# A change to a kernel

A Trainium2 kernel in Tile for eight cores. Each change is traced through the code before it is run; then its result is given, and at the end why.

## The inputs

From the reference program:

~~~python
kernel_name = 'mk_adj_resnorm_d2_adj_256_c4acf1'
~~~

The reference program's inputs, by name, type and shape, before any split over the cores:

~~~text
x: bfloat16 [128, 128, 256]
adj: bfloat16 [128, 128, 128]
L0_gnn_w_se: bfloat16 [3, 256]
L0_gnn_b_se: bfloat16 [3]
L0_gnn_conv1_w: bfloat16 [256, 256, 1]
L0_gnn_bn1_g: bfloat16 [256]
L0_gnn_bn1_b: bfloat16 [256]
L0_gnn_bn1_m: bfloat16 [256]
L0_gnn_bn1_v: bfloat16 [256]
L0_gnn_conv2_w: bfloat16 [256, 256, 17]
L0_gnn_bn2_g: bfloat16 [256]
L0_gnn_bn2_b: bfloat16 [256]
L0_gnn_bn2_m: bfloat16 [256]
L0_gnn_bn2_v: bfloat16 [256]
L0_gnn_w_msg: bfloat16 [256, 256]
L0_gnn_b_msg: bfloat16 [256]
L0_gnn_w_ih: bfloat16 [768, 512]
L0_gnn_b_ih: bfloat16 [768]
L0_gnn_w_hh: bfloat16 [768, 256]
L0_gnn_b_hh: bfloat16 [768]
L1_gnn_weight: bfloat16 [256, 256]
L1_gnn_bias: bfloat16 [256]
~~~

## The kernel

This version passes the check below. Parts that the changes do not touch are left out, as marked.

~~~python
import concourse.bass as bass
import concourse.tile as tile
from concourse import mybir
BF = mybir.dt.bfloat16
F32 = mybir.dt.float32
AF = mybir.ActivationFunctionType
OP = mybir.AluOpType
EPS = 1e-5
LV = 2
Q = 1 << LV
MB = 128 // Q
PADM = 8 // Q
M = MB + 2 * PADM
NB = 16
GB = 4
NG = NB // GB
GROUPS = [(b, 2) for b in range(0, 16, 2)] + [(14, 1), (15, 1)]
TAPS = 17
NBASE = 2 * (TAPS + 1)
NSUM = 2 * 20
def bitrev(v):
    r = 0
    for _ in range(LV):
        r = (r << 1) | (v & 1)
        v >>= 1
    return r
def input_shard_spec():
    a = ("core_a", "core_b", "hbm")
    return {"x": (a, None, None), "adj": (a, None, None), "L0_gnn_conv2_w": (a, None, None),
            "L0_gnn_w_msg": (a, None), "L0_gnn_w_ih": (a, None), "L0_gnn_w_hh": (a, None)}
def fir_leaves(taps, phases, sub, depth):
    if depth == 0:
        return [(taps, phases[0])]
    a, b = taps[0::2], taps[1::2]
    s = [t | (b[i] if i < len(b) else frozenset()) for i, t in enumerate(a)]
    e, o = phases[0::2], phases[1::2]
    ze = e[1:] + [(e[0][0], e[0][1] + 1)]
    d0 = lambda: [sub(u, v) for u, v in zip(e, o)]
    d2 = lambda: [sub(u, v) for u, v in zip(ze, o)]
    return (fir_leaves(a, d0(), sub, depth - 1) + fir_leaves(s, o, sub, depth - 1)
            + fir_leaves(b, d2(), sub, depth - 1))
def kernel(tc, ins, outs):
    nc = tc.nc
    V, G, A, T = nc.vector, nc.gpsimd, nc.scalar, nc.tensor
    ins = {k: v[tuple(slice(None) for _ in v.shape)] for k, v in ins.items()}
    out = outs[0][:, :, :]
    x, adj = ins["x"], ins["adj"]
    groups = [list(range(8))]
    from contextlib import ExitStack
    with ExitStack() as es:
        cp = es.enter_context(tc.tile_pool(name="const", bufs=1))
        wk = es.enter_context(tc.tile_pool(name="work", bufs=2))
        w1 = es.enter_context(tc.tile_pool(name="work1", bufs=1))
        big = es.enter_context(tc.tile_pool(name="big", bufs=1))
        pcv = es.enter_context(tc.tile_pool(name="pcv", bufs=3, space=bass.MemoryType.PSUM))
        pm = es.enter_context(tc.tile_pool(name="pm", bufs=5, space=bass.MemoryType.PSUM))
        def bank(name):
            return pm.tile([128, 512], F32, name=name, tag="mm")
        def bankb(name):
            return pm.tile([128, 1024], BF, name=name, tag="mm")
        xs = [big.tile([128, GB, 256], BF, name=f"xs{g}", offset=17408 + 2048 * g) for g in range(NG)]
        adjn = cp.tile([128, NB, 128], BF, name="adjn")
        w1n = cp.tile([128, 2, 256], BF, name="w1n")
        w2n = big.tile([32, 256 * TAPS], BF, name="w2n", offset=0)
        gn = big.tile([96, 768], BF, name="gn", offset=8704)
        wmn = big.tile([32, 256], BF, name="wmn", offset=10240)
        wBs = big.tile([128, 32, NBASE], BF, name="wBs", offset=10752)
        wSs = big.tile([128, 32, NSUM], BF, name="wSs", offset=13056)
        wGs = big.tile([128, 96, 6], BF, name="wGs", offset=15616)
        wB = cp.tile([128, 256, NBASE], BF, name="wB")
        wS = cp.tile([128, 256, NSUM], BF, name="wS")
        wG = cp.tile([128, 768, 6], BF, name="wG")
        wL = cp.tile([128, 2, 256], BF, name="wL")
        wsen = cp.tile([3, 256], BF, name="wsen")
        rowsA = cp.tile([8, 128], BF, name="rowsA")
        rowsB = cp.tile([20, 128], BF, name="rowsB")
        bmsg = cp.tile([128, 256], BF, name="bmsg")
        bL = cp.tile([128, 256], BF, name="bL")
        bse = cp.tile([128, 3], BF, name="bse")
        S, C = nc.sync, nc.scalar
        RB = cp.tile([128, NG, 512], BF, name="RB")
        ident = cp.tile([128, 128], BF, name="ident")
        rowof = {}
        def ldrows(q, tile_, names, base):
            r = 0
            for nm in names:
                t = ins["L0_gnn_" + nm]
                n = t.shape[0] // 128
                rowof[nm] = base + r
                q.dma_start(out=tile_[r:r + n, :], in_=t.rearrange("(t p) -> t p", p=128))
                r += n
        def ldx(g):
            S.dma_start(out=xs[g][:], in_=x[GB * g:GB * g + GB].rearrange("b n d -> n b d"))
        def load_first():
            S.dma_start(out=w2n[:], in_=ins["L0_gnn_conv2_w"].rearrange("o i k -> o (i k)"))
            C.dma_start(out=wmn[:], in_=ins["L0_gnn_w_msg"])
            ldx(0)
            C.dma_start(out=w1n[:], in_=ins["L0_gnn_conv1_w"].rearrange("(t p) i k -> p t (i k)", p=128))
            ldx(1)
            C.dma_start(out=wsen[:], in_=ins["L0_gnn_w_se"])
            ldx(2)
            C.dma_start(out=bse[:], in_=ins["L0_gnn_b_se"].unsqueeze(0).to_broadcast([128, 3]))
            ldx(3)
            C.dma_start(out=bmsg[:], in_=ins["L0_gnn_b_msg"].unsqueeze(0).to_broadcast([128, 256]))
        def load_rows():
            ldrows(G, rowsA, ("bn1_v", "bn1_g", "bn1_m", "bn1_b"), 0)
            ldrows(G, rowsB, ("bn2_v", "bn2_g", "bn2_m", "bn2_b", "b_ih", "b_hh"), 8)
        def late_loads():
            S.dma_start(out=adjn[:], in_=adj.rearrange("b n m -> n b m"))
            S.dma_start(out=gn[:, 0:512], in_=ins["L0_gnn_w_ih"])
            S.dma_start(out=gn[:, 512:768], in_=ins["L0_gnn_w_hh"])
            S.dma_start(out=bhnr[:], in_=ins["L0_gnn_b_hh"].unsqueeze(0)[:, 512:768])
            S.dma_start(out=wL[:], in_=ins["L1_gnn_weight"].rearrange("(t p) o -> p t o", p=128))
            S.dma_start(out=bL[:], in_=ins["L1_gnn_bias"].unsqueeze(0).to_broadcast([128, 256]))
        perm = cp.tile([128, 128], BF, name="perm")
        invp = cp.tile([128, 128], BF, name="invp")
        def stage_const0():
            V.memset(RB[:, NG - 1], 0.0)
            V.memset(ident[:], 1.0)
            G.affine_select(out=ident[:], in_=ident[:], compare_op=OP.is_equal, fill=0.0, base=0,
                            pattern=[[-1, 128]], channel_multiplier=1)
            for q in range(Q):
                V.tensor_copy(perm[:].rearrange("p (q m) -> p q m", m=MB)[:, q], ident[:, bitrev(q)::Q])
        mhalf = cp.tile([128, 8], F32, name="mhalf")
        hp = cp.tile([128, 2, Q, NB, M], BF, name="hp")
        ones = cp.tile([128, 128], BF, name="ones")
        row1 = cp.tile([1, 128], BF, name="row1")
        def stage_const1():
            V.memset(ones[:], 1.0 / 256)
            V.memset(row1[:], 1.0)
            V.memset(ones2[:], 1.0)
            V.memset(mhalf[:], -0.5)
            for kt in range(2):
                v = hp[:, kt].rearrange("p q b m -> p (q b) m")
                V.memset(v[:, :, 0:PADM], 0.0)
                V.memset(v[:, :, PADM + MB:M], 0.0)
            V.memset(tabL[:], 0.0)
            V.memset(tabR[:], 0.0)
            V.memset(tabL[:, :, 14:16], -1.0)
            V.memset(tabR[:, :, 12:14], 1.0)
        vec = cp.tile([128, 28], F32, name="vec")
        sc = {k: (cp.tile([128, 2], F32, name="scale" + k), cp.tile([128, 2], F32, name="bias" + k)) for k in "12"}
        brz = cp.tile([128, 4], F32, name="brz")
        bhnr = cp.tile([1, 256], BF, name="bhnr")
        ones2 = cp.tile([1, 256], BF, name="ones2")
        def vc(nm, n=2, off=0):
            return vec[:, rowof[nm] + off:rowof[nm] + off + n]
        def stage_vec(k):
            rows, r0, n = ((rowsA, 0, 8), (rowsB, 8, 20))[k == "2"]
            pv = bankb("pv")
            T.transpose(pv[:, 0:n], rows[:], ident[0:n, 0:n])
            V.tensor_copy(vec[:, r0:r0 + n], pv[:, 0:n])
            s_, b_ = sc[k]
            V.tensor_scalar(s_[:], vc(f"bn{k}_v"), EPS, None, OP.add)
            G.tensor_tensor(s_[:], s_[:], mhalf[:, 0:2], OP.pow)
            V.tensor_tensor(s_[:], s_[:], vc(f"bn{k}_g"), OP.mult)
            V.tensor_tensor(b_[:], s_[:], vc(f"bn{k}_m"), OP.mult)
            V.tensor_tensor(b_[:], vc(f"bn{k}_b"), b_[:], OP.subtract)
            if k == "2":
                V.tensor_tensor(brz[:], vc("b_ih", 4), vc("b_hh", 4), OP.add)
                V.tensor_scalar(brz[:, 0:2], brz[:, 0:2], 0.5, None, OP.mult)
                V.tensor_scalar(brz[:, 2:4], brz[:, 2:4], -0.5, None, OP.mult)
        evac_ctr = [0]
        def evac(o, i):
            evac_ctr[0] += 1
            if evac_ctr[0] % 2:
                A.copy(o, i)
            else:
                V.tensor_copy(o, i)
        def wtrans(dst, nat, n_ot, n_kt):
            for kt in range(n_kt):
                for o0 in range(0, n_ot, 8):
                    n = min(8, n_ot - o0)
                    p = bankb("wt")
                    for j in range(n):
                        T.transpose(p[:, 128 * j:128 * j + 128], nat[:, o0 + j, 128 * kt:128 * kt + 128], ident[:])
                    evac(dst[:, kt, 128 * o0:128 * (o0 + n)], p[:, 0:128 * n])
        w1T = cp.tile([128, 2, 256], BF, name="w1T")
        wseT = cp.tile([128, 2, 4], BF, name="wseT")
        def gather(dst, src, sem):
            gc[0].remote_dma_broadcast_einops(dst, src, remote_sem=sem, repeat="R p f -> S p R f")
        wBv, wSv, wGv = [w[:].rearrange("p (r o) s -> p r (o s)", r=8) for w in (wB, wS, wG)]
        gc = [None]
        def landed(dst, k):
            gc[0].wait_inc(gc[0].sems[k], 16, acquire=[dst])
        def stage_pack():
            for kt in range(2):
                p = bankb("wt")
                nat = w2n[:].rearrange("p (i k) -> p i k", k=TAPS)
                for k in range(TAPS):
                    T.transpose(p[:, 32 * k:32 * k + 32], nat[:, 128 * kt:128 * kt + 128, k], ident[0:32, 0:32])
                T.transpose(p[:, 32 * TAPS:32 * TAPS + 32], wmn[:, 128 * kt:128 * kt + 128], ident[0:32, 0:32])
                pk = p[:, 0:32 * (TAPS + 1)].rearrange("p (k o) -> p o k", o=32)
                dst = wBs[:, :, kt * (TAPS + 1):(kt + 1) * (TAPS + 1)]
                if kt:
                    A.copy(dst, pk)
                else:
                    V.tensor_copy(dst, pk)
            gather(wBv, wBs[:].rearrange("p o s -> p (o s)"), gc[0].sems[0])
        def stage_sums():
            W = wBs[:].rearrange("p o (t k) -> p o t k", t=2)
            D = wSs[:].rearrange("p o (t k) -> p o t k", t=2)
            V.tensor_tensor(D[:, :, :, 0:8], W[:, :, :, 0:16:2], W[:, :, :, 1:16:2], OP.add)
            V.tensor_tensor(D[:, :, :, 8:12], W[:, :, :, 0:16:4], W[:, :, :, 2:16:4], OP.add)
            V.tensor_tensor(D[:, :, :, 12:16], W[:, :, :, 1:16:4], W[:, :, :, 3:16:4], OP.add)
            V.tensor_tensor(D[:, :, :, 16:20], D[:, :, :, 0:8:2], D[:, :, :, 1:8:2], OP.add)
            gather(wSv, wSs[:].rearrange("p o s -> p (o s)"), gc[0].sems[1])
        def stage_packg():
            p = bankb("wt")
            for kt in range(6):
                T.transpose(p[:, 96 * kt:96 * kt + 96], gn[:, 128 * kt:128 * kt + 128], ident[0:96, 0:96])
            evac(wGs[:], p[:, 0:576].rearrange("p (k o) -> p o k", o=96))
            gather(wGv, wGs[:].rearrange("p o s -> p (o s)"), gc[0].sems[2])
        def stage_warm(n):
            p = bank("warm")
            for _ in range(n):
                T.matmul(p[:], lhsT=RB[:, NG - 1, 0:128], rhs=RB[:, NG - 1], start=True, stop=True)
        def stage_inv():
            pi_ = bankb("pinv")
            T.transpose(pi_[:, 0:128], perm[:], ident[:])
            V.tensor_copy(invp[:], pi_[:, 0:128])
        def stage_wse():
            pse = bankb("pse")
            for kt in range(2):
                T.transpose(pse[:, 4 * kt:4 * kt + 3], wsen[:, 128 * kt:128 * kt + 128], ident[0:3, 0:3])
            V.tensor_copy(wseT[:, :, 0:3], pse[:, 0:8].rearrange("p (k c) -> p k c", c=4)[:, :, 0:3])
        xT = cp.tile([128, 2, NB * 128], BF, name="xT")
        adjT = cp.tile([128, NB, 128], BF, name="adjT")
        nmpT = big.tile([128, 2, NB * 128], BF, name="nmpT", offset=25600)
        tabL = cp.tile([128, NB, 32], BF, name="tabL")
        tabR = cp.tile([128, NB, 32], BF, name="tabR")
        def stage_x(g):
            p = bankb("px")
            for kt in range(2):
                for b in range(GB):
                    T.transpose(p[:, 512 * kt + 128 * b:512 * kt + 128 * b + 128],
                                xs[g][:, b, 128 * kt:128 * kt + 128], perm[:])
            sl = slice(512 * g, 512 * g + 512)
            V.tensor_copy(xT[:, :, sl], p[:].rearrange("p (k c) -> p k c", k=2))
        def stage_c1(g):
            sl = slice(512 * g, 512 * g + 512)
            for ot in range(2):
                p = bank("pc1")
                for kt in range(2):
                    T.matmul(p[:], lhsT=w1T[:, kt, 128 * ot:128 * ot + 128], rhs=xT[:, kt, sl],
                             start=(kt == 0), stop=(kt == 1))
                A.activation(hp[:, ot, :, GB * g:GB * g + GB, PADM:PADM + MB].rearrange("p q b m -> p b q m"),
                             p[:].rearrange("p (b q m) -> p b q m", q=Q, b=GB), AF.Relu,
                             bias=sc["1"][1][:, ot:ot + 1], scale=sc["1"][0][:, ot:ot + 1])
        def stage_s():
            ps = bank("ps")
            for b in range(NB):
                for kt in range(2):
                    T.matmul(ps[:, 4 * b:4 * b + 3], lhsT=xT[:, kt, 128 * b:128 * b + 128], rhs=wseT[:, kt, 0:3],
                             start=(kt == 0), stop=(kt == 1))
            s = w1.tile([128, NB, 3], F32, name="s")
            s2 = w1.tile([128, NB, 3], F32, name="s2")
            sq = w1.tile([128, NB, 1], F32, name="sq")
            V.tensor_tensor(s[:], ps[:, 0:4 * NB].rearrange("p (b c) -> p b c", c=4)[:, :, 0:3],
                            bse[:].unsqueeze(1).to_broadcast([128, NB, 3]), OP.add)
            tl, tr = tabL[:], tabR[:]
            V.tensor_copy(tr[:, :, 0:3], s[:])
            V.tensor_tensor(tr[:, :, 6:9], s[:], tr[:, :, 0:3], OP.subtract)
            V.tensor_copy(tr[:, :, 3:6], tr[:, :, 0:3])
            V.tensor_copy(tr[:, :, 9:12], tr[:, :, 6:9])
            for c, o in ((0, 0), (3, 6), (6, 0), (9, 6)):
                V.tensor_scalar(tl[:, :, c:c + 3], tr[:, :, o:o + 3], 2.0, None, OP.mult)
            V.tensor_tensor(s2[:], s[:], s[:], OP.mult)
            V.tensor_tensor(sq[:], s2[:, :, 0:1], s2[:, :, 1:2], OP.add)
            V.tensor_tensor(sq[:], sq[:], s2[:, :, 2:3], OP.add)
            V.tensor_copy(tr[:, :, 14:15], sq[:])
            V.tensor_tensor(tr[:, :, 15:16], sq[:], tr[:, :, 14:15], OP.subtract)
            V.tensor_scalar(tl[:, :, 12:14], tr[:, :, 14:16], -1.0, None, OP.mult)
        at = cp.tile([128, NB, 128], BF, name="at")
        msg = big.tile([128, NB, 256], BF, name="msg", offset=17408)
        LT = cp.tile([128, NG, 128], BF, name="LT")
        apall = big.tile([128, NB, Q, MB], BF, name="apall", offset=25600)
        def stage_adj(g):
            bs = slice(GB * g, GB * g + GB)
            ap_ = apall[:, bs]
            src = adjn[:, bs].rearrange("p b (m a c) -> p b a c m", a=2, c=2)
            for c in range(2):
                G.tensor_copy(ap_.rearrange("p b (c a) m -> p b c a m", c=2)[:, :, c], src[:, :, :, c])
            p = bankb("pa")
            for b in range(GB):
                T.transpose(p[:, 128 * b:128 * b + 128], ap_[:, b].rearrange("p q m -> p (q m)"), ident[:])
            A.copy(adjT[:, bs].rearrange("p b n -> p (b n)"), p[:, 0:512])
        def stage_tab():
            pt = bankb("pt")
            for g in range(NG):
                bs = slice(GB * g, GB * g + GB)
                T.transpose(pt[:, 128 * g:128 * g + 128], tabL[:, bs].rearrange("p b c -> p (b c)"), ident[:])
                T.transpose(pt[:, 512 + 128 * g:640 + 128 * g], tabR[:, bs].rearrange("p b c -> p (b c)"), invp[:])
            V.tensor_copy(LT[:].rearrange("p g m -> p (g m)"), pt[:, 0:512])
            for b in range(GB):
                (A.copy if b % 2 else V.tensor_copy)(RB[32 * b:32 * b + 32, :, 128 * b:128 * b + 128],
                       pt[32 * b:32 * b + 32, 512:1024].rearrange("p (g n) -> p g n", g=NG))
        def stage_dist(g):
            pd = bank("pd")
            T.matmul(pd[:], lhsT=LT[:, g], rhs=RB[:, g], start=True, stop=True)
            ex = wk.tile([128, 512], BF, name="ex")
            A.activation(ex[:], pd[:], AF.Exp)
            bs = slice(GB * g, GB * g + GB)
            (G if g > 1 else V).tensor_tensor(at[:, bs].rearrange("p b n -> p (b n)"), ex[:],
                            adjT[:, bs].rearrange("p b n -> p (b n)"), OP.mult)
        def stage_msg(g):
            bs = slice(GB * g, GB * g + GB)
            for h in range(GB // 2):
                p = bank("pm_")
                b0 = GB * g + 2 * h
                for b2 in range(2):
                    o = p[:, 256 * b2:256 * b2 + 256]
                    for kt in range(2):
                        T.matmul(o, lhsT=xT[:, kt, 128 * (b0 + b2):128 * (b0 + b2 + 1)],
                                 rhs=wB[:, :, kt * (TAPS + 1) + TAPS], start=(kt == 0), stop=(kt == 1 and not g % 2))
                    if g % 2:
                        T.matmul(o, lhsT=row1[:], rhs=bmsg[0:1, :], start=False, stop=True)
                if g % 2:
                    A.activation(msg[:, b0:b0 + 2].rearrange("p b d -> p (b d)"), p[:], AF.Relu)
                else:
                    V.tensor_tensor(msg[:, b0:b0 + 2], p[:].rearrange("p (b d) -> p b d", b=2),
                                    bmsg[:].unsqueeze(1).to_broadcast([128, 2, 256]), OP.add)
            if not g % 2:
                V.tensor_scalar(msg[:, bs], msg[:, bs], 0.0, None, OP.max)
        def stage_nmp(g):
            for dt in range(2):
                p = bank("pn")
                for b in range(GB):
                    T.matmul(p[:, 128 * b:128 * b + 128], lhsT=msg[:, GB * g + b, 128 * dt:128 * dt + 128],
                             rhs=at[:, GB * g + b].rearrange("p (m h j) -> p j h m", h=2, j=2), start=True, stop=True)
                evac(nmpT[:, dt, 512 * g:512 * g + 512], p[:])
        slots = {}
        def add_slot(s):
            slots[s] = len(slots)
        for k in range(TAPS):
            add_slot(frozenset([k]))
# ... lines 337 to 344 left out
        def tapw(tap, kt, ot):
            i = slots[tap]
            o = slice(128 * ot, 128 * ot + 128)
            return wB[:, o, kt * (TAPS + 1) + i] if i < TAPS else wS[:, o, kt * 20 + i - TAPS]
        sig = []
        def stage_pre(b0, nb):
            cache = {}
            n = [0]
            def ap(view):
                t, sh = view
                return t, sh
            def sub(u, v):
                key = (u, v)
                if key in cache:
                    return cache[key]
                (ku, su), (kv, sv) = u, v
                lu, lv = lens[ku] - su, lens[kv] - sv
                ln = min(lu, lv)
                sig.append(wk.tile([128, 2, nb, M], BF, name=f"sig{n[0]}"))
                k = ("s", len(sig) - 1)
                lens[k] = ln
                n[0] += 1
                (G if b0 and n[0] % 3 == 0 else V).tensor_tensor(
                    src(k)[:, :, :, 0:ln], src(ku)[:, :, :, su:su + ln], src(kv)[:, :, :, sv:sv + ln], OP.subtract)
                cache[key] = (k, 0)
                return cache[key]
            lens = {("h", p): M for p in range(Q)}
            def src(k):
                if k[0] == "h":
                    return hp[:, :, bitrev(k[1]), b0:b0 + nb, :]
                return sig[k[1]][:]
            lv = fir_leaves([frozenset([k]) for k in range(TAPS)], [(("h", p), 0) for p in range(Q)], sub, LV)
            return [(taps, lambda kt, i, k=k, sh=sh: src(k)[:, kt, :, sh + i:sh + i + MB])
                    for taps, (k, sh) in lv]
        xcT = {}
        cst = {}
        BASE = [(0, 0), (0, 2), (2, 0), (2, 2)]
        REST = [(0, 1), (2, 1), (1, 0), (1, 2), (1, 1)]
        def stage_conv(g, ot, leaves, part=None, mid=None):
            b0, nb = GB * g, GB
            W_, LW = 128 * nb, nb * MB
            cs = slice(128 * b0, 128 * b0 + W_)
            if part != "rest":
                if ot == 0:
                    xcT[g] = wk.tile([128, 2, W_], BF, name="xc")
                cst[g, ot] = (wk.tile([128, 3, LW], F32, name="m1"), wk.tile([128, 3, 2, LW], BF, name="u"),
                              {j: pcv.tile([128, 512], F32, name="pc") for j in (0, 2, 1)})
            xc = xcT[g]
            m1, u, pcs = cst[g, ot]
            order = {"base": BASE, "rest": REST}.get(part, [(a_, b_) for a_ in (0, 2, 1) for b_ in (0, 2, 1)])
            for j1, j2 in order:
                pc = pcs[j1]
                taps, view = leaves[3 * j1 + j2]
                o = pc[:, LW * j2:LW * j2 + LW].rearrange("p (b m) -> p b m", m=MB)
                mm = [(i, kt) for kt in range(2) for i in range(len(taps))]
                for c, (i, kt) in enumerate(mm):
                    T.matmul(o, lhsT=tapw(taps[i], kt, ot),
                             rhs=view(kt, i), start=(c == 0), stop=(c == len(mm) - 1))
                if j2 != 1:
                    continue
                A.copy(m1[:, j1], pc[:, LW:2 * LW])
                pj = pc[:, 0:4 * LW].rearrange("p (h c) -> p h c", c=2 * LW)[:, :, 0:LW]
                V.tensor_tensor(u[:, j1], pj, m1[:, j1].unsqueeze(1).to_broadcast([128, 2, LW]), OP.add)
            if part == "base":
                return
            if mid:
                mid()
            v = wk.tile([128, W_], BF, name="v")
            vv = v[:].rearrange("p (b q m) -> p q b m", q=Q, m=MB)
            uv = u[:].rearrange("p a h (b m) -> p (a h) b m", m=MB)
            V.tensor_tensor(vv, uv[:, 0:4], uv[:, 2:6], OP.add)
            v2 = wk.tile([128, W_], BF, name="v2")
            V.scalar_tensor_tensor(v2[:], v[:], sc["2"][0][:, ot:ot + 1], xT[:, ot, cs], OP.mult, OP.add)
            A.activation(xc[:, ot], v2[:], AF.Relu, bias=sc["2"][1][:, ot:ot + 1])
        yT_t = {}
        gst = {}
        def stage_gate(g):
            b0, nb = GROUPS[g]
            W_ = 128 * nb
            cs = slice(128 * b0, 128 * b0 + W_)
            def mm(p, c0, parts):
                ks = []
                if "h" in parts:
                    ks += [(4 + kt, xT[:, kt, cs]) for kt in range(2)]
                if "i" in parts:
                    ks += [(2 + kt, nmpT[:, kt, cs]) for kt in range(2)]
                    ks += [(kt, xcT[b0 // GB][:, kt, 128 * (b0 % GB):128 * (b0 % GB) + W_]) for kt in range(2)]
                for c, (w, r_) in enumerate(ks):
                    T.matmul(p, lhsT=wG[:, c0:c0 + 128, w], rhs=r_, start=(c == 0), stop=(c == len(ks) - 1))
            yT = wk.tile([128, 2, W_], BF, name="yT")
            xT2 = wk.tile([128, 2, W_], BF, name="xT2")
            V.tensor_scalar(xT2[:], xT[:, :, cs], 2.0, None, OP.mult)
            yT_t[g] = yT
            rr = wk.tile([128, 2, W_], BF, name="rr")
            zz = wk.tile([128, 2, W_], BF, name="zz")
            nn = wk.tile([128, 2, W_], BF, name="nn")
            tt = wk.tile([128, 2, W_], F32, name="tt")
            pr, ph = bank("pr"), bank("ph")
            def both(p, c0, parts):
                for ot in range(2):
                    mm(p[:, W_ * ot:W_ * ot + W_], c0 + 128 * ot, parts)
                return [p[:, W_ * ot:W_ * ot + W_] for ot in range(2)]
            for ot, p in enumerate(both(pr, 0, "hi")):
                A.activation(rr[:, ot], p, AF.Tanh, bias=brz[:, ot:ot + 1], scale=0.5)
            V.tensor_scalar(rr[:], rr[:], 0.5, 0.5, OP.mult, OP.add)
            for ot, p in enumerate(both(ph, 512, "h")):
                V.scalar_tensor_tensor(tt[:, ot], p, vc("b_hh", 1, 4 + ot), rr[:, ot], OP.add, OP.mult)
            gst[g] = (xT2, both, yT, rr, zz, nn, tt, cs, W_)
        def stage_gate2(g):
            xT2, both, yT, rr, zz, nn, tt, cs, W_ = gst[g]
            pi, pz = bank("pi"), bank("pz")
            for ot, p in enumerate(both(pi, 512, "i")):
                V.tensor_tensor(tt[:, ot], p, tt[:, ot], OP.add)
                A.activation(nn[:, ot], tt[:, ot], AF.Tanh, bias=vc("b_ih", 1, 4 + ot))
            for ot, p in enumerate(both(pz, 256, "hi")):
                A.activation(zz[:, ot], p, AF.Tanh, bias=brz[:, 2 + ot:3 + ot], scale=-0.5)
            V.tensor_scalar(zz[:], zz[:], 0.5, 0.5, OP.mult, OP.add)
            V.tensor_tensor(nn[:], nn[:], xT[:, :, cs], OP.subtract)
            V.tensor_tensor(nn[:], nn[:], zz[:], OP.mult)
            V.tensor_tensor(yT[:], xT2[:], nn[:], OP.add)
        XH0 = 128 * 12
        xh = at[:, 0:8].rearrange("p (k b) n -> p k (b n)", k=2)
        def stage_half():
            G.tensor_scalar(xh, xT[:, :, XH0:], 0.5, None, OP.mult)
            G.tensor_scalar(bhnr[:], bhnr[:], 0.5, None, OP.mult)
        PACK = {6: {"pr": (0, 0), "ph": (1, 0), "pi": (2, 0), "pz": (3, 0)},
                8: {"pr": (0, 0), "pz": (0, 256), "ph": (1, 0), "pi": (1, 256)}}
        PACK[9] = PACK[8]
        def bankc():
            return pcv.tile([128, 512], F32, name="pc")
        def tg_a(g, *banks):
            b0, nb = GROUPS[g]
            W_ = 128 * nb
            cs = slice(128 * b0, 128 * b0 + W_)
            t = {k: wk.tile([128, 2, W_], BF, name=f"{k}_{nb}") for k in ("yT", "rr", "zz", "nn", "cc", "qq")}
            t["rt"] = wk.tile([128, 2, W_], BF if nb == 2 else F32, name=f"rt_{nb}g")
# ... lines 481 to 486 left out
            def first(k):
                i_ = PACK[g][k][0]
                new = i_ not in used
                used.add(i_)
                return new
# ... lines 492 to 515 left out
        def tg_c(g, eng):
            t, reg, W_, cs, b0 = gst[g]
            V.scalar_tensor_tensor(t["rt"][:], t["rr"][:], 1.0, reg["ph"], OP.add, OP.mult)
            if W_ == 128:
                tg_i(g)
            eng.tensor_scalar(t["qq"][:], t["zz"][:], -0.5, 1.5, OP.mult, OP.add)
            eng.tensor_scalar(t["zz"][:], t["zz"][:], 0.5, 0.5, OP.mult, OP.add)
            eng.tensor_tensor(t["cc"][:], t["qq"][:], xT[:, :, cs], OP.mult)
        def tg_i(g):
            t, reg, W_, cs, b0 = gst[g]
            if W_ == 128:
                V.tensor_tensor(t["rt"][:], reg["pi"], t["rt"][:], OP.add)
                return
            for ot in range(2):
                T.matmul(reg["pi"][:, ot], lhsT=ident[:], rhs=t["rt"][:, ot], start=False, stop=(ot == 1))
        def tg_n(g):
            t, reg, W_, cs, b0 = gst[g]
            for ot in range(2):
                A.activation(t["nn"][:, ot], (reg["pi"] if W_ == 256 else t["rt"])[:, ot], AF.Tanh, bias=vc("b_ih", 1, 4 + ot))
        def tg_d(g):
            t = gst[g][0]
            V.tensor_tensor(t["nn"][:], t["nn"][:], t["zz"][:], OP.mult)
            V.tensor_tensor(t["yT"][:], t["cc"][:], t["nn"][:], OP.add)
        tst = {}
        def to_p(g, bank2=None):
            nb = GROUPS[g][1]
            yT = yT_t[g]
# ... lines 543 to 553 left out
        def to_s(g):
            nb = GROUPS[g][1]
            py, p = tst[g]
            st = wk.tile([128, nb, 6], F32, name=f"st_{nb}")
            mv = wk.tile([128, nb, 2], F32, name=f"mv_{nb}")
            for b in range(nb):
                V.bn_stats(st[:, b], py[:, 256 * b:256 * b + 256])
            for b in range(nb):
                V.bn_aggr(mv[:, b], st[:, b])
            rs = rstd_of(mv, nb, f"rs_{nb}")
            ys = wk.tile([128, nb * 256], BF, name=f"ys_{nb}")
            us = wk.tile([128, nb * 256], BF, name=f"us_{nb}")
            A.copy(ys[:], py[:, 0:256 * nb])
            if g == 6:
                A.copy(us[:], p[:, 0:256 * nb])
            tst[g] += [rs, ys, us]
        def to_u(g):
            nb = GROUPS[g][1]
            py, p, rs, ys, us = tst[g]
            V.tensor_copy(us[:], p[:, 0:256 * nb])
        def to_2(g):
            b0, nb = GROUPS[g]
            rs = tst[g][2]
            sA = wk.tile([128, nb, 128], BF, name=f"sA_{nb}")
            sI = wk.tile([128, nb, 128], BF, name=f"sI_{nb}")
            for b in range(nb):
                V.tensor_scalar(sA[:, b], adjT[:, b0 + b], rs[:, b:b + 1], None, OP.mult)
                V.tensor_scalar(sI[:, b], invp[:], rs[:, b:b + 1], None, OP.mult)
            tst[g] += [sA, sI]
        def to_3(g, bank1=None):
            nb = GROUPS[g][1]
            py, p, rs, ys, us, sA, sI = tst[g]
            po = bank1() if bank1 else bank("po")
            for b in range(nb):
                c = slice(256 * b, 256 * b + 256)
                T.matmul(po[:, c], lhsT=row1[:], rhs=bL[0:1, :], start=True, stop=False)
                T.matmul(po[:, c], lhsT=sA[:, b], rhs=us[:, c], start=False, stop=False)
                T.matmul(po[:, c], lhsT=sI[:, b], rhs=ys[:, c], start=False, stop=True)
            ost[g] = po
        wLc = cp.tile([128, 2, 256], BF, name="wLc")
        def stage_wL():
            p = bank("pw")
            for kt in range(2):
                T.matmul(p[:, 0:256], lhsT=ones[:], rhs=wL[:, kt], start=(kt == 0), stop=(kt == 1))
            for kt in range(2):
                V.scalar_tensor_tensor(wLc[:, kt], p[:, 0:256], -1.0, wL[:, kt], OP.mult, OP.add)
        def rstd_of(mv, nb, name):
            ve = wk.tile([128, nb], F32, name=name + "v")
            rs = wk.tile([128, nb], F32, name=name)
            V.tensor_scalar(ve[:], mv[:, :, 1], EPS, None, OP.add)
            G.tensor_tensor(rs[:], ve[:], mhalf[:, 0:nb], OP.pow)
            return rs
        ost = {}
        def out_1(g):
            b0, nb = GROUPS[g]
            yT = yT_t[g]
            py = bankb("py")
            for b in range(nb):
                for kt in range(2):
                    T.transpose(py[:, 256 * b + 128 * kt:256 * b + 128 * kt + 128],
                                yT[:, kt, 128 * b:128 * b + 128], ident[:])
            st = wk.tile([128, nb, 6], F32, name="st")
            mv = wk.tile([128, nb, 2], F32, name="mv")
            for b in range(nb):
                V.bn_stats(st[:, b], py[:, 256 * b:256 * b + 256])
            for b in range(nb):
                V.bn_aggr(mv[:, b], st[:, b])
            rs = rstd_of(mv, nb, "rs")
            p = bank("pp")
            for b in range(nb):
                for kt in range(2):
                    T.matmul(p[:, 256 * b:256 * b + 256], lhsT=yT[:, kt, 128 * b:128 * b + 128],
                             rhs=wLc[:, kt], start=(kt == 0), stop=(kt == 1))
            ost[g] = (py, rs, p)
        def out_2(g):
            nb = GROUPS[g][1]
            py, rs, p = ost[g]
            x1 = wk.tile([128, nb, 256], BF, name="x1")
            su = wk.tile([128, nb, 256], BF, name="su")
            for b in range(nb):
                A.activation(su[:, b], p[:, 256 * b:256 * b + 256], AF.Copy, scale=rs[:, b:b + 1])
                V.scalar_tensor_tensor(x1[:, b], py[:, 256 * b:256 * b + 256], rs[:, b:b + 1], bL[:],
                                       OP.mult, OP.add)
            ost[g] = (x1, su)
        def stage_out(g):
            out_1(g)
            out_2(g)
        def outb_0(g):
            b0, nb = GROUPS[g]
            x1, su = ost[g]
            p = bank("po")
            for b in range(nb):
                T.matmul(p[:, 256 * b:256 * b + 256], lhsT=adjT[:, b0 + b], rhs=su[:, b], start=True, stop=False)
                T.matmul(p[:, 256 * b:256 * b + 256], lhsT=invp[:], rhs=x1[:, b], start=False, stop=True)
            ost[g] = p
        def outb_1(g, mid=None):
            nb = GROUPS[g][1]
            p = ost[g]
            st2 = wk.tile([128, nb, 6], F32, name=f"st2_{nb}")
            mv2 = wk.tile([128, nb, 2], F32, name=f"mv2_{nb}")
            for b in range(nb):
                V.bn_stats(st2[:, b], p[:, 256 * b:256 * b + 256])
            if mid:
                mid()
            for b in range(nb):
                V.bn_aggr(mv2[:, b], st2[:, b])
            ost[g] = (p, mv2, rstd_of(mv2, nb, f"rt_{nb}"))
        def outb_2(g, on_v=()):
            nb = GROUPS[g][1]
            p, mv2, rs = ost[g]
            oN = wk.tile([128, nb, 256], BF, name=f"oN_{nb}")
            if len(on_v) < nb:
                nm = wk.tile([128, nb], F32, name=f"rtn_{nb}")
                V.scalar_tensor_tensor(nm[:], mv2[:, :, 0], -1.0, rs[:], OP.mult, OP.mult)
            for b in range(nb):
                src = p[:, 256 * b:256 * b + 256]
                if b in on_v:
                    V.tensor_scalar(oN[:, b], src, mv2[:, b, 0:1], rs[:, b:b + 1], OP.subtract, OP.mult)
                else:
                    A.activation(oN[:, b], src, AF.Identity, bias=nm[:, b:b + 1], scale=rs[:, b:b + 1])
            oNs[g] = oN
        def stage_outb(g):
            outb_0(g)
            outb_1(g)
            outb_2(g)
        oNs = {}
        dst = out.rearrange("(r b) n d -> r n b d", r=8)
        def stage_send(*gs):
            evs = [big.tile([128, 8, GROUPS[g][1] * 256], BF, name=f"ev{g % 3}_{GROUPS[g][1]}", offset=(0, 8192, 17408)[g % 3])
# ... lines 683 to 693 left out
        def store(g, ev):
            b0, nb = GROUPS[g]
            for r in range(8):
                S.dma_start(out=dst[r, :, b0:b0 + nb], in_=ev[:, r].rearrange("p (b d) -> p b d", b=nb))
        n = 8
        lv = {}
        def block(g):
            return (GB * g, GB)
        E = mybir.EngineType
        with tc.manual_schedule(engines={E.PE}):
            with tc.manual_schedule(engines={E.Pool, E.DVE, E.Activation, E.SP}):
                with tc.collective(replica_groups=groups, shared_outs=[wBv, wSv, wGv], sems=3) as cc:
                    gc[0] = cc
                    load_first()
                    stage_const0()
                    load_rows()
                    stage_warm(5)
                    G.memset(RB[:, 0:NG - 1], 0.0)
                    stage_inv()
                    stage_const1()
                    stage_pack()
                    V.tensor_copy(adjn[0:1, 0, 0:1], wBs[0:1, 0, 0:1])
                    late_loads()
                    stage_x(0)
                    wtrans(w1T, w1n, 2, 2)
                    stage_vec("1")
                    stage_x(1)
                    stage_c1(0)
                    stage_x(2)
                    stage_sums()
                    stage_c1(1)
                    stage_x(3)
                    stage_c1(2)
                    stage_wse()
                    stage_s()
                    stage_c1(3)
                    for g in range(NG):
                        stage_adj(g)
                    stage_tab()
                    for g in range(NG):
                        stage_dist(g)
                    landed(wBv, 0)
                    stage_msg(0)
                    stage_msg(1)
                    lv[0] = stage_pre(*block(0))
                    stage_msg(2)
                    stage_msg(3)
                    stage_packg()
                    stage_nmp(0)
                    stage_vec("2")
                    stage_conv(0, 0, lv[0], "base")
                    stage_nmp(1)
                    landed(wSv, 1)
                    stage_conv(0, 0, lv[0], "rest")
                    stage_conv(0, 1, lv[0])
                    stage_nmp(2)
                    lv[1] = stage_pre(*block(1))
                    stage_nmp(3)
                    landed(wGv, 2)
                    stage_wL()
            with tc.manual_schedule(engines={E.Pool}):
                for k in range(NG - 1):
                    a, b = 2 * k, 2 * k + 1
                    if k:
# ... lines 758 to 767 left out
                    if k:
                        stage_send(a - 1)
                    if k == NG - 2:
                        break
                    stage_conv(k + 1, 1, lv[k + 1])
# ... lines 773 to 778 left out
                with tc.manual_schedule(engines={E.DVE, E.Activation, E.SP}):
# ... lines 780 to 788 left out
                    evs = [big.tile([128, 8, 512], BF, name="ev5t", offset=17408)[:],
                           big.tile([128, 8, 512], BF, name="ev6t", offset=0)[:],
# ... lines 791 to 793 left out
                    with tc.collective(replica_groups=groups, shared_outs=list(evs.values()), sems=4) as cc:
                        sem = dict(zip(units, cc.sems))
                        def tsend(g):
                            cc.remote_dma_broadcast_einops(evs[g], oNs[g][:].rearrange("p b d -> p (b d)"),
                                                           remote_sem=sem[g], repeat="R p f -> S p R f")
                        def tstore(g):
                            cc.wait_inc(sem[g], 16, acquire=[evs[g]])
                            store(g, evs[g])
                        B = lambda: bank("tb")
# ... lines 803 to 849 left out
~~~

## The check

Each version is built for the chip and then run in the instruction-level simulator with its race detector on. The run must end, and the outputs must be finite and agree with the reference within bounds. A version can fail by a data race, a semaphore race, a deadlock, NaN or inf, wrong values, a read of memory that it has not written, or a refusal by the build. The simulator fills memory that was never written with NaN and refuses most reads of bytes that still belong to an earlier tile. Tile gives a tile its slot at its first write; tiles of one tag take their slots in the order in which the code first writes them, while other ready work may be reordered; a deadlock over slots is found when the kernel is built.

## Change 1, to the kernel above

~~~diff
--- before.py
+++ after.py
@@ -101,12 +101,12 @@
             ldx(2)
             C.dma_start(out=bse[:], in_=ins["L0_gnn_b_se"].unsqueeze(0).to_broadcast([128, 3]))
             ldx(3)
+            S.dma_start(out=adjn[:], in_=adj.rearrange("b (k j) m -> (b k) j m", j=16))
             C.dma_start(out=bmsg[:], in_=ins["L0_gnn_b_msg"].unsqueeze(0).to_broadcast([128, 256]))
         def load_rows():
             ldrows(G, rowsA, ("bn1_v", "bn1_g", "bn1_m", "bn1_b"), 0)
             ldrows(G, rowsB, ("bn2_v", "bn2_g", "bn2_m", "bn2_b", "b_ih", "b_hh"), 8)
         def late_loads():
-            S.dma_start(out=adjn[:], in_=adj.rearrange("b n m -> n b m"))
             S.dma_start(out=gn[:, 0:512], in_=ins["L0_gnn_w_ih"])
             S.dma_start(out=gn[:, 512:768], in_=ins["L0_gnn_w_hh"])
             S.dma_start(out=bhnr[:], in_=ins["L0_gnn_b_hh"].unsqueeze(0)[:, 512:768])
@@ -274,17 +274,15 @@
         at = cp.tile([128, NB, 128], BF, name="at")
         msg = big.tile([128, NB, 256], BF, name="msg", offset=17408)
         LT = cp.tile([128, NG, 128], BF, name="LT")
-        apall = big.tile([128, NB, Q, MB], BF, name="apall", offset=25600)
-        def stage_adj(g):
-            bs = slice(GB * g, GB * g + GB)
-            ap_ = apall[:, bs]
-            src = adjn[:, bs].rearrange("p b (m a c) -> p b a c m", a=2, c=2)
-            for c in range(2):
-                G.tensor_copy(ap_.rearrange("p b (c a) m -> p b c a m", c=2)[:, :, c], src[:, :, :, c])
-            p = bankb("pa")
-            for b in range(GB):
-                T.transpose(p[:, 128 * b:128 * b + 128], ap_[:, b].rearrange("p q m -> p (q m)"), ident[:])
-            A.copy(adjT[:, bs].rearrange("p b n -> p (b n)"), p[:, 0:512])
+        def stage_adj():
+            for h in range(2):
+                p = bankb("pa")
+                for j in range(8):
+                    T.transpose(p[:, 128 * j:128 * j + 128],
+                                adjn[:, 8 * h + j].rearrange("p (m a c) -> p c a m", a=2, c=2), ident[:])
+                (A.copy if h else V.tensor_copy)(
+                    adjT[:].rearrange("p b (k j) -> p (b k) j", j=16)[:, :, 8 * h:8 * h + 8],
+                    p[:].rearrange("p (j c) -> p c j", j=8))
         def stage_tab():
             pt = bankb("pt")
             for g in range(NG):
@@ -712,7 +710,7 @@
                     stage_inv()
                     stage_const1()
                     stage_pack()
-                    V.tensor_copy(adjn[0:1, 0, 0:1], wBs[0:1, 0, 0:1])
+                    V.tensor_copy(gn[0:1, 0:1], wBs[0:1, 0, 0:1])
                     late_loads()
                     stage_x(0)
                     wtrans(w1T, w1n, 2, 2)
@@ -720,26 +718,25 @@
                     stage_x(1)
                     stage_c1(0)
                     stage_x(2)
-                    stage_sums()
+                    stage_wse()
                     stage_c1(1)
                     stage_x(3)
+                    stage_s()
+                    stage_sums()
                     stage_c1(2)
-                    stage_wse()
-                    stage_s()
                     stage_c1(3)
-                    for g in range(NG):
-                        stage_adj(g)
+                    stage_adj()
                     stage_tab()
+                    stage_packg()
+                    landed(wBv, 0)
+                    stage_msg(1)
                     for g in range(NG):
                         stage_dist(g)
-                    landed(wBv, 0)
                     stage_msg(0)
-                    stage_msg(1)
                     lv[0] = stage_pre(*block(0))
+                    stage_msg(3)
+                    stage_nmp(0)
                     stage_msg(2)
-                    stage_msg(3)
-                    stage_packg()
-                    stage_nmp(0)
                     stage_vec("2")
                     stage_conv(0, 0, lv[0], "base")
                     stage_nmp(1)
~~~

### Trace

1. Hunks in order.
   - Hunk 1: the load of `adjn` moves from `late_loads` to `load_first`, on the S queue. Its source view becomes `"b (k j) m -> (b k) j m"`, j=16.
   - Hunk 2: `apall` (big, offset 25600) and the Pool copies go. `stage_adj()` makes two `mm` banks of 8 transposes each and writes `adjT` through a strided view, V for h=0 and A for h=1.
   - Hunk 3: the gating copy targets `gn[0:1, 0:1]` instead of `adjn`.
   - Hunk 4: `stage_wse`, `stage_s`, `stage_sums`, `stage_packg`, `landed(wBv, 0)`, the msg stages, dist and nmp(0) are reordered.

2. The load. `adj` is [16, 128, 128], with b step 16384. With j=16, k runs over 8 with step 2048, and 8*2048 = 16384, so (b k) merges into one dim of 128 with step 2048. The shape is [128, 16, 128] and so is `adjn`. Partition 0 holds b=0, n=0..15. Partition 9 holds b=1, n=16..31. Partition 127 holds b=15, n=112..127. The SBUF side steps partitions in dim 0 only, and each row is one 4096-byte run. bf16 goes to bf16, so no cast is asked of an SP-issued DMA.

3. Does anything else use `adjn` in the old layout? The gate copy now names `gn`, and `stage_adj` is the only printed reader. `adjn` is a const tile with its own storage, so the early write waits for no earlier owner.

4. The transposes. For h=0, j=0 the input is `adjn[:, 0]` seen as `"p (m a c) -> p c a m"`: c 2 of step 1, a 2 of step 2, m 32 of step 4. The output row is 64c + 32a + m' for source column 4m'+2a+c. The old path stored q=(c a) into `ap_` from `src[:, :, :, c]` and then flattened (q m), which gives the same row number. Output column (b k) carries adj[b, 16k+j, m]. For j=7, h=1 this is n=16k+15.

5. Is this operand legal for TensorE? It has the partition dim plus three free dims, which fits the 4-D layout that the Trainium skill gives for an SBUF operand ("SBUF — State Buffer"). The steps are not mergeable, so it cannot be written as 2-D, whereas the removed call flattened `ap_` first. The moving operand in `stage_nmp` also has three free dims, but that shows nothing about the data operand of a transpose. The operand covers 128 elements per partition in 128 partitions. The Trainium skill does not say whether a builder check compares in_'s dims with out's. That risk stays open, with no rule found against the form.

6. PSUM. `bankb` is 1024 bf16, or 2048 bytes, one bank. Transposes j=0..7 write columns 128j..128j+127, the last ending at 1024. Each run is even and starts on a 4-byte boundary, so the word pairing of bf16 transposes puts each element at its own place. Nothing accumulates. The bank is read once, by V for h=0 or by A for h=1, after all eight writes. The two halves are separate tiles of the five-slot tag, so V and A never share a bank.

7. The evacuation. The source `"p (j c) -> p c j"` is [128, 128, 8]. The destination is `adjT` with b step 128 and k step 16. 8*16 = 128 merges, giving [128, 128, 16] sliced to 8 columns. For h=0, c=9, j=3 the write lands at 9*16+3 = 147, which is b=1, n=19. Partition 9 and j=3 of `adjn` is b=1, n=16+3=19, so they agree. For h=1, c=127, j=7: 2032+15 = 2047, b=15, n=127. Both halves together fill `adjT`, and its readers (`stage_dist`, `outb_0`, `to_2`) keep the old meaning.

8. The gate. `V.tensor_copy(gn[0:1, 0:1], wBs[0:1, 0, 0:1])` is [1,1] on both sides. `gn` occupies 8704..10240, between `w2n` (0..8704) and `wmn` (10240..10752), and overlaps neither. Does the stray value survive? The DMA into `gn[:, 0:512]` follows in program order, covers row 0 column 0, and is a tracked write after write. `stage_packg` therefore reads w_ih there.

9. Removal of `apall`. It shared 25600 with `nmpT` (25600..33792). `nmpT`'s first write in `stage_nmp(0)` now has no predecessor there. `xs` end at 17408+8192 = 25600, so there is no overlap.

10. `stage_wse` and `stage_s` earlier. `wseT` is written by V from `wsen` before `stage_s` reads it. All sixteen `xT` blocks exist after `stage_x(3)`. `tabL` and `tabR` come from `stage_const1`. `bse` is loaded in `load_first`. `stage_sums` still follows `stage_pack`, which writes `wBs`.

11. `stage_packg` before `landed(wBv, 0)`. Could Pool block? Its queue becomes send 0, send 1, send 2, wait 0. Send 2 needs `wGs`. evac has counted 2 in `wtrans`, so this call is the third, odd, on A. A by then needs only c1(2), c1(3), adj and tab, none of which depends on a landed buffer. PE's transposes need `gn`, whose load needs only the gate. Every core has issued send 0 before its own wait 0, so no cycle forms. The semaphores are distinct, `sems[0]`, `sems[1]`, `sems[2]`, each waited at 16 once, so no increment can stand in for another. `wGv` is still acquired before its readers.

12. `stage_msg(1)` first. It is now the first writer of `msg` (17408..25600), which lies over `xs0..3`. The xs readers are the transposes of `stage_x(0..3)`, all earlier. It reads `wB` after `landed(wBv, 0)`, `row1` from const1 and `bmsg`. All are written.

13. `stage_dist` after `stage_msg(1)`. LT and RB come from `stage_tab`, `adjT` from `stage_adj`. Order is then msg(0), pre, msg(3), nmp(0), msg(2), nmp(1), nmp(2), nmp(3). nmp(0) reads msg blocks 0..3 from msg(0). nmp(1) needs msg(1), nmp(2) needs msg(2), nmp(3) needs msg(3): each precedes. `at` is complete from dist.

14. Slots over `mm`. Each tile in the reordered region is drained by a reader placed in the same stage, so in-order queues free the five slots. PE waiting in msg(1) for wB holds no tile that Pool's wait needs. `ex` has two slots, each freed by its multiply on V or G. No deadlock appears.

15. Space. `apall` goes and nothing is added. The sections left out after line 758 are untouched. Whether unseen lines use `adjn` or `apall` is not shown.

16. Weighing. Layout, ordering, semaphores and slots all close. The riskiest new access is the unflattened, strided `adjn[:, 8 * h + j]` operand of the transposes. Its values close with the `adjT` view `"p b (k j) -> p (b k) j"`, while a builder refusal of its shape stays a residual doubt. The forecast is a pass, with a build refusal as the next candidate.

Verdict before the run: it passes the check (chance of passing: 80 in 100).

### Result

The version was refused by the build.

~~~text
AssertionError: matmul: the stationary operand (lhsT) lowers to [[2048, 128], [1, 2], [2, 2], [4, 32]], which must be a [K, M] pattern with exactly one free dimension (got 4 dims including the partition dim); slice or rearrange lhsT so its free dims merge (the compiler back end: "RHS AP can only have one free dimension")
~~~

## Trying a fix

The message describes the data operand of `T.transpose` in `stage_adj`. `adjn` has 16*128 = 2048 elements per partition, hence [2048, 128]; the view `"p (m a c) -> p c a m"` adds c [1, 2], a [2, 2] and m [4, 32]. A transpose makes its data the stationary operand, which may have one free dimension, and these three do not merge. Step 5 of the trace raised the doubt but found no rule. The line that set it off is the new transpose input, put in place of the flat `ap_`. The identity cannot supply the order, because output rows follow the stationary columns. A repair must store the columns in (c a m) order first. Pool copies into `apall` do this; the merged load, two banks and strided evacuation can stay. Other printed transposes have one free dimension.

~~~diff
--- before.py
+++ after.py
@@ -275,10 +275,15 @@
         msg = big.tile([128, NB, 256], BF, name="msg", offset=17408)
         LT = cp.tile([128, NG, 128], BF, name="LT")
+        apall = big.tile([128, NB, Q, MB], BF, name="apall", offset=25600)
         def stage_adj():
             for h in range(2):
+                ap_ = apall[:, 8 * h:8 * h + 8]
+                src = adjn[:, 8 * h:8 * h + 8].rearrange("p b (m a c) -> p b a c m", a=2, c=2)
+                for c in range(2):
+                    G.tensor_copy(ap_.rearrange("p b (c a) m -> p b c a m", c=2)[:, :, c], src[:, :, :, c])
                 p = bankb("pa")
                 for j in range(8):
                     T.transpose(p[:, 128 * j:128 * j + 128],
-                                adjn[:, 8 * h + j].rearrange("p (m a c) -> p c a m", a=2, c=2), ident[:])
+                                ap_[:, j].rearrange("p q m -> p (q m)"), ident[:])
                 (A.copy if h else V.tensor_copy)(
                     adjT[:].rearrange("p b (k j) -> p (b k) j", j=16)[:, :, 8 * h:8 * h + 8],
~~~

Each stationary operand becomes 128 consecutive elements, the form that the passing kernel used. The copies keep its row order, 64c + 32a + m, with eight blocks per half. `apall` takes 25600 to 29696 again, and `nmpT` is first written there only after the transposes have been issued. The main remaining risk is a fault hidden until now in the reordered stages or in the strided evacuation of `adjT`, both traced without a conflict. Chance of passing: 83 in 100.

The patched version passed the check.

The pass confirms that a flat stationary operand removes the refusal and that no further fault stops the check; the patched version was not run on a chip. The patch cures the fault for the check. It keeps the merged load, the strided evacuation and the new stage order, but takes back the dropping of the Pool copies and of `apall`, which again shares bytes with `nmpT`. No other printed transpose needs mending. The try is too strong where it says that a repair must store the columns in (c a m) order first. The message also names slicing: four transposes per block, each taking 32 columns at step 4 and writing its own 32 output partitions, would each have one free dimension. That form was not run.

## Why change 1 failed

The deciding rule, one free dimension for `lhsT`, comes from the message. The Trainium skill's TensorE page gives a transpose as `out = in.T @ identity` and a matmul as `lhsT.T @ rhs`, which puts the data on the stationary side. For the transpose operands here, two free dims merge when the outer step equals the inner step times the inner count. Before the change, `ap_[:, b].rearrange("p q m -> p (q m)")` was contiguous and met that.

On a chip. The build refuses this version, so no program exists and nothing reaches a chip.

The trace in hindsight. Step 5 went wrong. It looked at the right operand and rightly found its steps "not mergeable", but leaned on the general 4-D operand layout and left the doubt open as "no rule found against the form". It never asked which matmul operand a transpose's data becomes. It noted that the removed call flattened `ap_` first but drew nothing from that, and the only operand with several free dims that it set beside this one was the moving operand in `stage_nmp`, the other role. The printed code gave a hint: every stationary operand and transpose input shown in the old kernel has one free dim, strided ones such as `wG[:, c0:c0 + 128, w]` included. Step 16 carried the doubt only as the runner-up, with 80 for a pass. The patched version passed with the load, the evacuation and the new stage order unaltered, so the doubt of step 5 was the one that mattered to the check.

Step 11 is also false where it puts "wait 0" in Pool's queue. `landed` calls `wait_inc` without blocking, which only declares a coming count and executes nothing. This core's later accesses to the acquired `wBv` wait. The step's finding of no cycle does not depend on the error. Step 14 repeats the error where it speaks of "Pool's wait": there is no such wait on Pool, and its finding on the slots does not need one.

To carry over. When a change feeds a rearranged view to a TensorE transpose as its data, or to a matmul as `lhsT`, treat that view as the stationary operand, lower it to step and count pairs, and check that its free dims merge into exactly one.
